# A change to a kernel

A Trainium2 kernel in raw Bass. Each change is traced through the code before it is run; then its result is given, and at the end why.

## The inputs

From the reference program:

~~~python
kernel_name = 'mk_vit_tower_postln_d2_tok_img768_r4_590d81'
~~~

The reference program's inputs, by name, type and shape:

~~~text
x: float32 [32, 96, 96, 3]
L0_tok_W_proj: float32 [768, 192]
L0_tok_b_proj: float32 [192]
L0_tok_cls_token: float32 [1, 1, 192]
L0_tok_pos_embedding: float32 [37, 192]
L0_attn_U_Q: float32 [96, 192]
L0_attn_V_Q: float32 [192, 96]
L0_attn_U_K: float32 [96, 192]
L0_attn_V_K: float32 [192, 96]
L0_attn_U_V: float32 [96, 192]
L0_attn_V_V: float32 [192, 96]
L0_attn_bias_q: float32 [192]
L0_attn_bias_k: float32 [192]
L0_attn_bias_v: float32 [192]
L0_attn_M_U: float32 [16, 64]
L0_attn_M_V: float32 [64, 16]
L0_ffn_slots: float32 [64, 192]
L0_ffn_scale: float32 [64]
L0_ffn_fc1_weight: float32 [64, 192, 768]
L0_ffn_fc1_bias: float32 [64, 768]
L0_ffn_fc2_weight: float32 [64, 768, 192]
L0_ffn_fc2_bias: float32 [64, 192]
L0_ffn_norm_weight: float32 [192]
L1_attn_Wq: float32 [192, 384]
L1_attn_Wk: float32 [192, 384]
L1_attn_Wv: float32 [192, 192]
L1_attn_lambda_p: float32 [12, 1, 1]
L1_attn_Wo: float32 [192, 192]
L1_attn_bo: float32 [192]
L1_ffn_P: float32 [8, 192, 16]
L1_ffn_C: float32 [8, 64, 16]
L1_ffn_W1: float32 [8, 64, 16, 32]
L1_ffn_b1: float32 [8, 64, 32]
L1_ffn_W2: float32 [8, 64, 32, 16]
L1_ffn_b2: float32 [8, 64, 16]
L1_ffn_G1: float32 [128, 64]
L1_ffn_g1b: float32 [64]
L1_ffn_G2: float32 [64, 192]
L1_ffn_g2b: float32 [192]
~~~

## The kernel

This version passes the check below. Parts that the changes do not touch are left out, as marked.

~~~python
from contextlib import ExitStack
import concourse.bass as bass
from concourse import mybir
B, T, D = 32, 37, 192
NPATCH = T - 1
PD = 768
PC = PD // 128
NH, HD = 12, 16
HH = NH // 2
FH = D // 2
R0 = 96
RM = 64
SLOTS = 64
# ... lines 14 to 17 left out
QB = 2 * QP
# ... lines 19 to 24 left out
SEG, SR, SM, SH, SK, SG = 8, 16, 64, 32, 4, 64
CH = SM * SH // 128
TC = 396
TP = 3 * TC
TT = 10
TZ = TT * 128
# ... lines 31 to 34 left out
LOW = -3.0e38
WORK = 12560
def tower(nc, io):
# ... lines 38 to 48 left out
    def nth(step, per, n):
        return step * per + n
# ... lines 51 to 53 left out
    with ExitStack() as ctx:
# ... lines 55 to 62 left out
        KH, ZW = 2 * QB * HH * T, SEG * TP // 2
        W1_WORDS = SEG * SM * SH // 2
        W1_AT = PARTS * 4 * TZ // 2 + ZW + 2 * 128 + 2 * SG + D
        early = sb("early", [128, PC * QB * T + PC * D + KH + 2 * SLOTS * B])
        stream = sb("stream", [128, W1_AT + W1_WORDS])
        def tenant(home, rows, at, shape, dt=f32):
            n = 1
            for x in shape:
                n *= x
            words = n // (2 if dt == bf16 else 1)
            ap = home[0:rows, at:at + words]
            if dt != f32:
                ap = ap.bitcast(dt)
            names = "abcde"[:len(shape)]
            kw = {c: x for c, x in zip(names, shape)}
            return ap.rearrange(f"p ({' '.join(names)}) -> p {' '.join(names)}", **kw)
        class Tenants:
            def __init__(self, home, at=0):
                self.home, self.at = home, at
            def __call__(self, shape, dt=f32):
                ap = tenant(self.home, shape[0], self.at, shape[1:], dt)
                n = 1
                for x in shape[1:]:
                    n *= x
                self.at += n // (2 if dt == bf16 else 1)
                assert self.at <= self.home.shape[1], (self.at, self.home.shape)
                return ap
        patches = tenant(early, 128, 0, [PC, QB, T])
        w_patch = tenant(early, 128, PC * QB * T, [PC, D])
        k_heads0 = tenant(early, FH, PC * QB * T + PC * D, [1, 2, QB, HH, T])
        y_tall = tenant(early, 128, PC * QB * T + PC * D + KH, [SLOTS, B])
        y_short = tenant(early, 128, PC * QB * T + PC * D + KH + SLOTS * B, [SLOTS, B])
        fc1_tall = tenant(stream, 128, 0, [2, GS, HID])
        fc1_short = tenant(stream, 128, 2 * TALL, [2, GS // 2, HID])
        fc1_tall2 = tenant(early, 128, 0, [GS, HID])
        fc1_short2 = tenant(early, 128, TALL, [GS // 2, HID])
        fc2_late2 = tenant(early, 128, TALL + SHORT, [2, GS, D])
        fc2_b2 = tenant(early, GS, TALL + SHORT + 2 * GS * D, [D])
        pair_rows = sb("pair_rows", [128, 2])
        fc2 = tenant(stream, 128, 2 * (TALL + SHORT), [2, HC, GS, D])
        fc1_b = tenant(stream, GS, 2 * (TALL + SHORT + FC2), [2, HID])
        k_heads1 = tenant(stream, FH, 12 * D, [2, 2, QB, HH, T])
        w1s = tenant(stream, ZR, W1_AT, [SEG, SM * SH], bf16)
        late = Tenants(stream)
        w_q1 = late([FH, 2, 2 * D])
        w_k1 = late([FH, 2, 2 * D])
        w_v1 = late([FH, 2, D])
        w_o1 = late([FH, 2, D])
        WIDE, FROM = (384, 384, 416), (0, 384, 768)
        def per_chunk(home, rows, at, shape, dt=f32):
            return [tenant(home, rows, a, shape + [cols], dt) for a, cols in zip(at, WIDE)]
        K1, K1_END = 12 * D, 12 * D + 4 * QB * HH * T
        W2_END = K1 + CH * SEG * 32
        gates = per_chunk(stream, 128, (0, W2_END, 0), [2, 2])
        w2 = tenant(stream, 128, K1, [CH, SEG, 32])
        score_w = tenant(stream, 128, K1_END, [SEG * SM])
        zs = per_chunk(early, ZR, (5440, 7104, 5440), [SEG], bf16)
        ones = tenant(early, ZR, 5440, [2 * (8640 - 5440)], bf16)
# ... lines 121 to 128 left out
        prep = Tenants(early, PC * QB * T + PC * D + KH)
# ... lines 130 to 141 left out
        w = Tenants(middle)
# ... lines 143 to 145 left out
        w = Tenants(middle)
# ... lines 147 to 153 left out
        slot_dir = prep([SLOTS, D])
        slots_t = sb("slots_t", [FH, 2, SLOTS])
        slot_sel = sb("slot_sel", [GS, 128])
        out1_b = sb("out1_b", [SG, 1])
        h1_all = sb("h1_all", [128, PAIRS, D])
        h3_all = h1_all
        combine_all = sb("combine_all", [128, PAIRS, ROWS])
        work = sb("work", [128, WORK])
        w = Tenants(work)
        v_blk = w([128, QB, HH, 2 * (HD + 1)])
        probs = w([128, 2, HH, 2, 64])
        fc2_first2 = tenant(work, 128, 0, [4, GS, D])
        h_in = w([128, QP, D])
        attn = w([128, QP, D])
        attn2 = w([128, 2, D])
        row_max = w([128, 2, NH])
        rsum = w([128, 2, 2, NH])
        stats = w([128, QP, 6])
        mv = w([128, QP, 2])
        rstd = w([128, QP])
        var_e = w([128, QP])
        h_out = w([128, QP, D])
        norms = w([128, 4, QP])
        small = w([128, 6, QP])
        rmx = w([128, 6, QP])
        shared = w.at
        H_STRIDE = 64
        h_t = w([FH, 2, QB, H_STRIDE])
        q_t = w([FH, 2, 2, QB * T])
        sq = attn2
        shifted = w([128, 2, NH, T])
        probs_t = w([128, 2, HH, ROWS])
        tok_t = w([FH, QP, 2, ROWS])
        xn = w([128, QP, D])
        xn_end = w.at
        tok = h_out
        xn_q = [xn, h_in]
        xn_pair = tenant(work, 128, shared + 2 * QB * H_STRIDE + 2 * QT, [QP, 128])
        r = Tenants(stream, 2 * (TALL + SHORT + FC2 + HID))
        cw2 = r([128, QP, SLOTS])
        dw = r([128, QP, T])
        dw2 = r([128, QP, T])
        disp = tenant(work, 128, xn_end, [QP, 2 * SLOTS])
        ce = r([128, QP, SLOTS])
        de = r([128, QP, T])
        cw = sb("cw", [128, QP, 2 * SLOTS])
        w = Tenants(work, shared)
        tall_ring = w([128, 2, GS * B])
        short_ring = w([128, 2, GS * B])
        hidden = w([128, 2, 2, HID // 2])
        hidden_t = w([128, 2, HC, 128])
        y_out = w([128, 2, D])
        moe_end = w.at
        gated = tenant(work, 128, 0, [8, 416])
        act_out = tenant(work, 128, shared, [12, 416])
        out_at = shared + 12 * 416
        out_t = tenant(stream, SG, W2_END + 4 * 384, [TP])
# ... lines 211 to 217 stand in the diff
        gate = w([128, SEG * SM])
        top8_a = w([128, SEG, 8])
        top4_a = w([128, SEG, 8])
        top_e_a = w([128, SEG, SK])
        gate_sum_a = w([128, 2, SEG])
        w = Tenants(early)
        scored_b = w([128, 2, SEG, SM + SK])
        top8_b = w([128, SEG, 8])
        top4_b = w([128, SEG, 8])
        top_e_b = w([128, SEG, SK])
        gate_sum_b = w([128, 2, SEG])
# ... lines 229 to 238 stand in the diff
        comb_r = w([128, QP, ROWS])
        P = ctx.enter_context(nc.psum_tensor("P", [128, 8, 512], f32))
        s_small = sem("s_small_loaded")
        s_psum0 = sem("s_psum_cleared")
        s_prep_pe = sem("s_prep_products")
        s_prep_dve = sem("s_prep_taken")
        s_prep_pool = sem("s_prep_powers")
        s_patches = sem("s_patches_loaded")
        s_wpatch = sem("s_patch_weights_loaded")
        s_emb = sem("s_embedded")
        s_hin = sem("s_h_in_ready")
        s_settled = sem("s_settled_waits")
        s_slot = sem("s_slot_direction_steps")
        s_consts = sem("s_consts_set")
        s_vz = sem("s_v_blk_cleared")
        s_prep_misc = sem("s_prep_weights")
        NORM = "resid stats mv var rstd h_out"
        TURN = "h_turned h_t"
        ATTENTION = ("q_made k_made v_made q_ready k_ready_a k_ready_v v_ready scores row_max shifted probs "
                     "probs_turned probs_t mixed sums normed")
        def layer_sems(p, *names):
            return {n: sem(f"{p}_{n}") for n in " ".join(names).split()}
        L0 = layer_sems("l0", TURN, ATTENTION, NORM)
        s_xw = sem("s_x_weighted")
        s_ms = sem("s_norm_steps")
        s_xn = sem("s_xn")
        s_n2 = sem("s_norm_squares")
        s_xp = sem("s_xn_pairs")
        s_tn = sem("s_tok_norms")
        s_tok = sem("s_tok")
        s_tokp = sem("s_tok_turned")
        s_tokt = sem("s_tok_t")
        s_lt = sem("s_logits_t")
        s_cd = sem("s_routing_steps")
        s_ce = sem("s_routing_exps")
        s_cp = sem("s_combine_turned")
        s_ct = sem("s_combine_t")
        s_dp = sem("s_dispatch_turned")
        s_dt = sem("s_dispatch")
        s_y = sem("s_slot_inputs")
        s_yt = sem("s_slot_inputs_taken")
        SMALL_LOADS = [
            (ident, "ident"), (hmask, "hmask"), (bmask, "bmask"), (rowc, "rowc"), (lam, "lam"),
            (v_q_t, "v_q_t"), (u_q_t, "u_q_t"), (v_k_t, "v_k_t"), (u_k, "u_k"), (v_v_t, "v_v_t"), (u_v, "u_v"),
            (m_u, "m_u"), (m_v, "m_v"), (bias_qk, "bias_qk"), (slots, "slots"), (slot_scale, "slot_scale"),
            (slot_sel, "slot_sel"), (out1_b, "out1_b")]
        SMALL = 16 * len(SMALL_LOADS)
        def pe_turn(pe, L, it, src, ready, per, past=0):
            for j in range(QP):
                pe.wait_ge(ready, nth(it, per, past * per + j + 1))
                for kc in range(2):
                    at = ((j % 2) * 2 + kc) * 128
                    mm = pe.transpose(P[0:FH, 4 + j // 2, at:at + ROWS],
                                      src[0:ROWS, j, kc * FH:(kc + 1) * FH], ident[0:ROWS, 0:ROWS])
                if j % 2:
                    mm.then_inc(L["h_turned"], 1)
        def take_turned(eng, copy, L, it, g, dst):
# ... lines 296 to 326 left out
        def pe_scores(pe, L, it, maps, u, k_heads):
# ... lines 328 to 340 left out
            mm.then_inc(L["scores"], 1)
# ... lines 342 to 365 left out
        def pe_attention(pe, L, it, maps, k_heads, after_first=None, before_turn=None, beside_mix=None,
                         room=None, late=None):
            U = QP * maps
            for k in range(U + 2):
# ... lines 370 to 385 left out
                if late:
                    late(k)
# ... lines 388 to 422 left out
        def dve_softmax(dve, L, it, maps, u):
            src = P[0:ROWS, u % 2, 0:NH * T].rearrange("p (h k) -> p h k", k=T)
            dve.wait_ge(L["scores"], nth(it, QP * maps, u + 1))
# ... lines 426 to 441 left out
        def act_attention(act, L, it, maps, after_first=None, late=None):
            U = QP * maps
            for k in range(U + 1):
# ... lines 445 to 450 left out
                if late:
                    late(k)
        def dve_norm(dve, L, it, maps, u):
# ... lines 454 to 458 left out
            step = nth(it, QP * (2 if maps == 1 else 5), j * (2 if maps == 1 else 5) + 2 * m)
            dve.tensor_scalar(r[:, 0, :], o[:, :, HD], 0.5, None, ALU.max).then_inc(L["sums"], 1)
            dve.wait_ge(L["sums"], step + 1)
            dve.reciprocal(r[:, 1, :], r[:, 0, :]).then_inc(L["sums"], 1)
            dve.wait_ge(L["sums"], step + 2)
            if m:
                dve.tensor_tensor(r[:, 0, :], r[:, 1, :], lam[0:ROWS, :], ALU.mult).then_inc(L["sums"], 1)
                dve.wait_ge(L["sums"], step + 3)
# ... lines 467 to 474 left out
        def dve_attention(dve, L, it, maps, between=None):
# ... lines 476 to 518 left out
        w = Tenants(stream, PARTS * 4 * TZ // 2 + ZW)
# ... lines 520 to 522 left out
        w = Tenants(stream, 12 * D + 4 * QB * HH * T)
        split_in = w([128, 5, 512])
        split_out = tenant(stream, 128, w.at - 384, [PARTS, 512], bf16)
        assert w.at + 384 <= PARTS * 4 * TZ // 2 + ZW
        y_dram = dram("y_dram", [2, SLOTS, PAIRS, D], f32)
        w1_dram = dram("w1_dram", [PARTS, 128, SM * SH], bf16)
        b1_dram = dram("b1_dram", [PARTS, 128, 128], bf16)
        z_dram = dram("z_dram", [PARTS, 128, TP], bf16)
        gate_dram = [dram(f"gate_dram{c}", [SM, 2, 2, 2, cols], f32) for c, cols in enumerate((384, 384, 416))]
# ... lines 532 to 560 left out
        s_z = sem("s_z_made")
# ... lines 562 to 566 left out
        s_zb = sem("s_mlp_padding_set")
        s_gq = sem("s_gates_taken")
        s_gd = sem("s_gate_rows_stored")
        s_sg = [sem(f"s_gates_spread_{u}") for u in range(len(spread_at))]
# ... lines 571 to 576 left out
        s_rp = sem("s_top_marked")
        s_gs = sem("s_gate_steps")
        s_gate = sem("s_gates")
        s_sh = sem("s_scores_shifted")
# ... lines 581 to 599 left out
        def load_third(sp):
            w = io["fc1"][2]
            sp.wait_ge(L0["scores"], QP * QUADS)
# ... lines 603 to 807 left out
        def steps(eng, step):
            step(0, True, False)
            with eng.Fori(1, QUADS - 1) as it:
                step(it, False, False)
            step(QUADS - 1, False, True)
        def l1_pe(pe):
# ... lines 814 to 827 left out
            def room(u):
# ... lines 829 to 833 left out
                elif u in (6, 7):
                    pe.wait_ge(s_gq, u - 5)
            def routing(k):
# ... lines 837 to 841 left out
                elif k in (1, 2, 4):
                    scores(pe, (1, 2, 4).index(k))
                    if k == 2:
                        project_z(pe, 1)
                elif k in (6, 7, 8):
                    turn_gates(pe, k - 6)
            def step(it, first, last):
# ... lines 849 to 862 left out
                else:
                    keep_busy(pe, 5)
                    pe.wait_ge(s_gq, FIRST)
# ... lines 866 to 881 left out
            steps(pe, step)
        def l1_dve(dve):
# ... lines 884 to 890 left out
            def step(it, first, last):
# ... lines 892 to 920 left out
            def last_between(with_bias, x3):
                def pads():
                    x3()
                    dve.memset(z[:, TOK:TZ], 0.0).then_inc(s_zb, 1)
                    dve.wait_ge(s_split, 20)
                    dve.wait_ge(s_split_out, 16 * 5)
                    for u in range(2):
                        dve.memset(scored[u][:, 0, :, SM:SM + SK], LOW).then_inc(s_zb, 1)
                        dve.memset(top4[u][:, :, SK:2 * SK], LOW).then_inc(s_zb, 1)
                    dve.wait_ge(s_zb, 5)
# ... lines 931 to 936 left out
                def fourth():
                    shares(dve, 0)
                    mark(dve, 1, 0, SEG)
                def fifth():
                    select(dve, 0)
                    top(2)
                def sixth():
                    shares(dve, 1)
                    mark(dve, 2, 0, SEG)
                    select(dve, 1)
                def seventh():
                    shares(dve, 2)
                    with_bias()
                    select(dve, 2)
# ... lines 951 to 958 left out
            steps(dve, step)
# ... lines 960 to 964 left out
        def l1_act(act):
            def routing(k):
                if k == 0:
                    take_z(act, 0)
                elif k == 1:
                    take_scores(act, 0)
                elif k == 2:
                    take_scores(act, 1)
                    take_z(act, 1)
                elif k == 3:
                    exps(act, 0)
                elif k == 4:
                    take_scores(act, 2)
                    exps(act, 1)
                elif k == 6:
                    exps(act, 2)
                    take_gates(act, 0)
                elif k in (7, 8):
                    take_gates(act, k - 6)
            def step(it, first, last):
# ... lines 985 to 996 left out
            steps(act, step)
# ... lines 998 to 1006 left out
        def l1_pool(pool):
            def stage(quad):
                pool.tensor_copy(comb_r[:, :, :], combine_all[:, ds(quad * QP, QP), :]).then_inc(s_cr, 1)
            def step(it, first, last):
# ... lines 1011 to 1018 left out
                elif it == 2:
                    split_w1(pool, 4)
                elif it == 3:
# ... lines 1022 to 1026 left out
                    shifted_scores(pool, 0)
                    shifted_scores(pool, 1)
                    scaled(pool, 0)
                    split_z(pool, 1)
                    shifted_scores(pool, 2)
                    scaled(pool, 1)
                    scaled(pool, 2)
# ... lines 1034 to 1042 left out
            for it in range(QUADS):
                step(it, it == 0, it + 1 == QUADS)
# ... lines 1045 to 1071 left out
        def prep_dve(dve):
# ... lines 1073 to 1075 left out
            dve.memset(cw[:, :, :], 0.0).then_inc(s_consts, 1)
# ... lines 1077 to 1124 left out
        def l0_pe(pe):
# ... lines 1126 to 1165 left out
            def turn_weights(q):
# ... lines 1167 to 1173 left out
                for j in range(QP):
                    mm = pe.transpose(P[:, combine_bank(q), j * ROWS:(j + 1) * ROWS], cw[0:ROWS, j, :], ident[0:ROWS, 0:ROWS])
# ... lines 1176 to 1271 left out
        def l0_dve(dve):
# ... lines 1273 to 1283 left out
            def shares(q):
# ... lines 1285 to 1293 left out
            def weights(q):
# ... lines 1295 to 1306 left out
                for e in range(2):
                    r = slice(64 * e, 64 * e + T)
                    dve.tensor_tensor(cw[r, :, e * SLOTS:(e + 1) * SLOTS], ce[r, :, :], spread(rmx[r, 2, :], 2, SLOTS),
# ... lines 1310 to 1353 left out
            for q in range(QUADS):
# ... lines 1355 to 1358 left out
                if q:
                    shares(q - 1)
# ... lines 1361 to 1379 left out
            shares(LAST)
# ... lines 1381 to 1386 left out
        def l0_act(act):
# ... lines 1388 to 1400 left out
            def exps(q):
# ... lines 1402 to 1421 left out
            for q in range(QUADS):
# ... lines 1423 to 1429 left out
                if q:
                    exps(q - 1)
# ... lines 1432 to 1443 left out
            exps(LAST)
            slot_rows(LAST - 1)
            dispatch(LAST)
            combine_rows(LAST)
            slot_rows(LAST)
        def l0_pool(pool):
            for q in range(QUADS):
                settle(pool, L0["mv"], QP * q + QP)
                var = mv[0:ROWS, :, 1]
                pool.tensor_scalar(norms[0:ROWS, 0, :], var, EPS, None, ALU.add).then_inc(s_ms, 1)
                pool.tensor_scalar(norms[0:ROWS, 1, :], var, 1.0 + EPS, EPS * EPS, ALU.mult, ALU.add).then_inc(L0["var"], 1)
                pool.wait_ge(s_ms, 4 * q + 1)
                pool.wait_ge(L0["var"], q + 1)
                pool.tensor_tensor(norms[0:ROWS, 2:4, :], norms[0:ROWS, 0:2, :], spread(negh[0:ROWS, :], 1, 2),
                                   ALU.pow).then_inc(L0["rstd"], 1)
                pool.wait_ge(L0["rstd"], q + 1)
                pool.tensor_tensor(small[0:ROWS, 1, :], norms[0:ROWS, 3, :], norms[0:ROWS, 3, :], ALU.mult).then_inc(s_ms, 1)
                settle(pool, s_n2, QP * q + QP)
                pool.wait_ge(s_ms, 4 * q + 2)
                pool.tensor_tensor(small[0:ROWS, 2, :], small[0:ROWS, 0, :], small[0:ROWS, 1, :], ALU.mult).then_inc(s_ms, 1)
                pool.wait_ge(s_ms, 4 * q + 3)
                pool.tensor_scalar(small[0:ROWS, 3, :], small[0:ROWS, 2, :], TINY, None, ALU.max).then_inc(s_ms, 1)
                pool.wait_ge(s_ms, 4 * q + 4)
                pool.tensor_tensor(small[0:ROWS, 4, :], small[0:ROWS, 3, :], negh[0:ROWS, :], ALU.pow).then_inc(s_tn, 1)
                for j in range(QP):
                    pool.tensor_scalar(h1_all[0:ROWS, q * QP + j, :], attn[0:ROWS, j, :], mv[0:ROWS, j, 0:1],
                                       norms[0:ROWS, 2, j:j + 1], ALU.subtract, ALU.mult).then_inc(L0["h_out"], 1)
                settle(pool, s_xn, QP * q + QP)
                if q:
                    settle(pool, s_y, 2 * q)
                pool.tensor_copy(xn_pair[0:ROWS, :, :].rearrange("p j (r a) -> p j r a", a=2),
                                 spread(xn_q[q % 2][0:ROWS, :, 128:D], 3, 2)).then_inc(s_xp, 1)
        def l0_sync(sp):
            sp.dma_start(w_patch[:, :, :], io["w_patch"]).then_inc(s_wpatch, 16)
            sp.dma_start(patches[:, :, :, :], io["patches"][0]).then_inc(s_patches, 16)
            sp.sem_inc(s_yt, 2)
            sp.sem_inc(LO["h_t"], QP)
            for u in range(2):
                sp.sem_inc(s_yd[u], 32)
            for dst, name in SMALL_LOADS:
                sp.dma_start(dst[:], io[name]).then_inc(s_small, 16)
            moe_sync_first(sp)
            for q in range(1, QUADS):
                sp.wait_ge(s_emb, 2 * q)
                sp.dma_start(patches[:, :, :, :], io["patches"][q]).then_inc(s_patches, 16)
            load_third(sp)
        CHUNKS = [(n * TC, min(TC, TOK - n * TC)) for n in range(3)]
        SPLIT = 12
        GROUP = [(c, sq, hh, i) for c in range(3) for sq in range(2) for hh in range(2) for i in range(CH // 2)]
        NG = len(GROUP) // 3
        UNITS = 3 * NG
        RING = len(spread_at)
        FIRST = 3
        def part_of(c):
            return slice(FROM[c], FROM[c] + WIDE[c])
        def chunk_of(t):
            return min(t // 3, 2)
        def within(t):
            c = chunk_of(t)
# ... lines 1503 to 1522 stand in the diff
            return (4, 6, 4)[t] if t < FIRST else 7 if t in (3, 4, 7, 8) else 6
        def hidden_bank(p):
            return 2 * (p % 3)
        def z_bank(n):
            return (6, 5, 7)[n]
        def columns(t):
            return slice(t * 128, (t + 1) * 128)
        def project_z(pe, n):
            at, cols = CHUNKS[n]
            for kc in range(2):
                mm = pe.matmul(P[:, z_bank(n), 0:cols], z_proj[:, kc, :],
                               x3_t[:, kc, :, :].rearrange("p b t -> p (b t)")[:, at:at + cols],
                               start=(kc == 0), stop=(kc == 1))
            mm.then_inc(s_z, 1)
        def take_z(act, n):
            at, cols = CHUNKS[n]
            act.wait_ge(s_z, n + 1)
            act.copy(z[:, at:at + cols], P[:, z_bank(n), 0:cols]).then_inc(s_zc, 1)
        def split_z(pool, n):
            at, cols = CHUNKS[n]
            zp, left, base = z_parts[n][:, :, 0:cols], z_left[n][:, 0:cols], 4 * n
            pool.wait_ge(s_zc, n + 1)
            if n == 1:
                pool.wait_ge(s_zd, 16)
            pool.tensor_copy(zp[:, 0, :], z[:, at:at + cols]).then_inc(s_zp, 1)
            pool.wait_ge(s_zp, base + 1)
            pool.tensor_tensor(left, z[:, at:at + cols], zp[:, 0, :], ALU.subtract).then_inc(s_zp, 1)
            pool.wait_ge(s_zp, base + 2)
            pool.tensor_copy(zp[:, 1, :], left).then_inc(s_zp, 1)
            pool.wait_ge(s_zp, base + 3)
            pool.tensor_tensor(zp[:, 2, :], left, zp[:, 1, :], ALU.subtract).then_inc(s_zp, 1)
        def scores(pe, t):
            pe.wait_ge(s_zc, 1 if t < 3 else 2 if t == 4 else 3)
            if t in (4, 6, 8):
                pe.wait_ge(s_sr, t)
            elif t in (5, 9):
                pe.wait_ge(s_ac, 1 if t == 5 else 3)
            elif t == 7:
                pe.wait_ge(s_ot, 1)
            if t == TT - 1:
                pe.wait_ge(s_zb, 1)
            pe.matmul(P[:, score_bank(t), :], z[:, columns(t)], score_w[:, :],
                      start=True, stop=True).then_inc(s_sc, 1)
        def turn_gates(pe, t):
            pe.wait_ge(s_gate, t + 1)
            if t in (3, 5, 7):
                pe.wait_ge(s_sr, t + 2)
            elif t in (4, 6, 8):
                pe.wait_ge(s_gq, t)
            for sg in range(4):
                mm = pe.transpose(P[:, gate_bank(t), sg * 128:(sg + 1) * 128],
                                  gate[:, sg * 128:(sg + 1) * 128], ident[:, :])
# ... lines 1575 to 1583 stand in the diff
            u = kit(t)
            act.wait_ge(s_te, t + 1)
            act.activation(top_e[u][:, :, :], top_e[u][:, :, :], ACT.Exp).then_inc(s_ge, 1)
            act.wait_ge(s_sh, t + 1)
            act.activation(gate_e[u][:, :], gate_e[u][:, :], ACT.Exp).then_inc(s_ge, 1)
        def take_gates(act, t):
            act.wait_ge(s_gt, t + 1)
            if t == 6:
                act.wait_ge(s_gd, 32 * 3)
                act.wait_ge(s_u2, NG // 2 + 1)
            act.copy(gates[chunk_of(t)][:, :, :, within(t)],
                     P[:, gate_bank(t), :].rearrange("p (a b t) -> p a b t", a=2, b=2)[:, :, :, 0:width(t)]).then_inc(s_gq, 1)
        def largest(dve, t, a, b):
# ... lines 1597 to 1604 stand in the diff
                mx.then_inc(s_mx, 1)
        def four(dve, t):
            u = kit(t)
            dve.wait_ge(s_mx, t + 1)
            dve.tensor_copy(top4[u][:, :, 0:SK], top8[u][:, :, 0:SK]).then_inc(s_t4, 1)
        def mark(dve, t, a, b):
            u = kit(t)
            if a == 0:
                dve.wait_ge(s_t4, t + 1)
            for s in range(a, b):
                rp = dve.match_replace(scored[u][:, 1, s, :], top4[u][:, s, :], scored[u][:, 0, s, :], LOW)
            if b == SEG:
                rp.then_inc(s_rp, 1)
        def shares(dve, t):
            u = kit(t)
            dve.wait_ge(s_ge, 2 * t + 1)
            dve.tensor_reduce(gate_sum[u][:, 0, :], top_e[u][:, :, :], AX, ALU.add).then_inc(s_gs, 1)
            dve.wait_ge(s_gs, 2 * t + 1)
            dve.reciprocal(gate_sum[u][:, 1, :], gate_sum[u][:, 0, :]).then_inc(s_gs, 1)
        def select(dve, t):
            u = kit(t)
            dve.wait_ge(s_gn, t + 1)
            dve.wait_ge(s_rp, t + 1)
            if t:
                dve.wait_ge(s_gt, t)
            dve.scalar_tensor_tensor(gate[:, :].rearrange("p (s m) -> p s m", m=SM), scored[u][:, 1, :, 0:SM], LOW,
                                     gate_e[u][:, :].rearrange("p (s m) -> p s m", m=SM),
                                     ALU.is_equal, ALU.mult).then_inc(s_gate, 1)
# ... lines 1633 to 1640 stand in the diff
                               top8[u][:, :, 0:1].to_broadcast([128, SEG, SM]), ALU.subtract).then_inc(s_sh, 1)
        def scaled(pool, t):
            u = kit(t)
            pool.wait_ge(s_gs, 2 * t + 2)
            pool.wait_ge(s_ge, 2 * t + 2)
            pool.tensor_tensor(gate_e[u][:, :].rearrange("p (s m) -> p s m", m=SM),
                               gate_e[u][:, :].rearrange("p (s m) -> p s m", m=SM),
                               spread(gate_sum[u][:, 1, :], 2, SM), ALU.mult).then_inc(s_gn, 1)
        def mlp_sync(sp):
            zv = z_dram.rearrange("n (s r) t -> n r s t", r=SR)
            def store_z(n):
                at, cols = CHUNKS[n]
                sp.wait_ge(s_zp, 4 * n + 4)
                sp.dma_start(z_dram.rearrange("n p t -> p n t")[:, :, at:at + cols],
                             z_parts[n][:, :, 0:cols]).then_inc(s_zd, 16)
            def stack_z(c):
                sp.wait_ge(s_zd, 16 * (c + 1))
                for k, part in enumerate((0, 1, 2, 0, 1, 0)):
                    sp.dma_start(zs[c][SR * k:SR * (k + 1), :, :], zv[part][:, :, part_of(c)]).then_inc(s_zs, 16)
            def store_gates(t):
                sp.wait_ge(s_gq, t + 1)
                c = chunk_of(t)
                for k in range(2):
                    dst = gate_dram[c].rearrange("m a b k t -> k m (a b) t")[k]
                    sp.dma_start(dst[:, :, within(t)], gates[c][SM * k:SM * (k + 1), :, :, within(t)].rearrange(
                        "p a b t -> p (a b) t")).then_inc(s_gd, 16)
            def load_spread(g):
                c, sq, hh, i = GROUP[g]
                if g % NG == 0:
                    sp.wait_ge(s_gd, 32 * (3, 6, TT)[c])
                if HOME[g] in HOME[:g]:
# ... lines 1672 to 1679 stand in the diff
            store_z(0)
            stack_z(0)
            store_z(1)
            stack_z(1)
            sp.wait_ge(L1["scores"], 2 * QP * QUADS)
            sp.dma_start(w2[:, :, :, :].rearrange("p c s k -> p (c s k)"),
                         io["w2"].rearrange("(e r) c s k -> r e (c s k)", r=SH)).then_inc(s_w1s, 16)
            for t in range(FIRST):
                store_gates(t)
            for g in range(3 * NG):
                if g == 14:
                    store_z(2)
                if g == NG + 5:
# ... lines 1693 to 1699 stand in the diff
            eng.wait_ge(LO["h_turned"], 2 * (QUADS - 1) + half + 1)
            src = P[0:FH, 7, :].rearrange("p (j k e r) -> p j k e r", j=2, k=2, e=2)
            for j in range(2):
                b = (QUADS - 1) * QB + 4 * half + 2 * j
                copy(x3_t[:, :, b:b + 2, :], src[:, j, :, :, 0:T]).then_inc(LO["h_t"], 1)
        def mlp_pe(pe):
            def turn_last(half):
                for j in (2 * half, 2 * half + 1):
                    pe.wait_ge(LO["h_out"], QP * (QUADS - 1) + j + 1)
                    if half:
                        pe.wait_ge(LO["h_t"], QP * QUADS + 2)
                    for kc in range(2):
                        at = ((j % 2) * 2 + kc) * 128
                        mm = pe.transpose(P[0:FH, 7, at:at + ROWS], h_out[0:ROWS, j, kc * FH:(kc + 1) * FH],
                                          ident[0:ROWS, 0:ROWS])
                mm.then_inc(LO["h_turned"], 1)
            def hidden_pair(p):
                g, x = p // 2, p % 2
                c, sq, hh, i = GROUP[g]
                if g % NG == 0 and x == 0:
                    pe.wait_ge(s_zs, 16 * 6 * (c + 1))
                if p == 2:
                    pe.wait_ge(LO["resid"], QP * QUADS)
                if p >= 3:
                    pe.wait_ge(s_ua, p - 2)
                for j in range(2):
                    seg = 4 * sq + 2 * x + j
                    mm = pe.matmul(P[:, hidden_bank(p) + j, 0:WIDE[c]],
                                   w1s[:, seg, (hh * (CH // 2) + i) * 128:(hh * (CH // 2) + i + 1) * 128],
                                   zs[c][:, seg, :], start=True, stop=True)
                mm.then_inc(s_u1, 1)
            def last_bias(c, sq):
                if c:
                    pe.wait_ge(s_ac, 2 * c - 1 + sq)
                    if sq:
                        pe.wait_ge(s_ot, c)
                if 2 * c + sq in (1, 2, 3, 4):
                    pe.wait_ge(s_gq, (5, 7, 9, 10)[2 * c + sq - 1])
                for b in range(2):
                    pe.matmul(P[:, 6 + sq, 0:WIDE[c]], b2[:, sq, b, :], gates[c][:, sq, b, :],
                              start=(b == 0), stop=False, skip_group_check=True)
            def expert_out(g):
                c, sq, hh, i = GROUP[g]
                if (hh, i) == (0, 0):
                    last_bias(c, sq)
                pe.wait_ge(s_ug, g + 1)
                for j in range(4):
                    mm = pe.matmul(P[32 * j:32 * j + 32, 6 + sq, 0:WIDE[c]], w2[:, hh * (CH // 2) + i, 4 * sq + j, :],
                                   gated[:, 4 * (g % 2) + j, 0:WIDE[c]],
                                   start=False, stop=(hh == 1 and i == CH // 2 - 1), skip_group_check=True)
                mm.then_inc(s_u2, 1)
            def out_hidden(c):
                pe.wait_ge(s_ac, 2 * c + 2)
                for sq in range(2):
                    mm = pe.matmul(P[0:SG, 7, 0:WIDE[c]], out1_w[:, sq, :], mlp_out[:, sq, 0:WIDE[c]], start=(sq == 0), stop=(sq == 1))
                mm.then_inc(s_o1, 1)
            pe.wait_ge(s_w1s, 16 * 10)
            pe.wait_ge(s_set, 1)
            hidden_pair(0)
            hidden_pair(1)
            for g in range(UNITS):
                if g + 1 < UNITS:
                    hidden_pair(2 * g + 2)
                    hidden_pair(2 * g + 3)
# ... lines 1764 to 1774 stand in the diff
                elif g == 3:
                    pe.wait_ge(LO["h_t"], QP + QP * QUADS)
                    project_z(pe, 2)
                if g > NG and g % NG == 3:
                    out_hidden(g // NG - 1)
            expert_out(3 * NG - 1)
            out_hidden(2)
        def mlp_act(act):
            def take_sum(c, sq):
                act.wait_ge(s_u2, c * NG + (sq + 1) * (NG // 2))
                if c == 0 and sq == 0:
                    act.wait_ge(s_zd, 16 * 3)
                act.copy(mlp_out[:, sq, 0:WIDE[c]], P[:, 6 + sq, 0:WIDE[c]]).then_inc(s_ac, 1)
            def out_rows(c):
                act.wait_ge(s_o1, c + 1)
                act.activation(out_t[:, part_of(c)], P[0:SG, 7, 0:WIDE[c]], ACT.Gelu_apprx_tanh,
                               bias=out1_b[:, 0:1]).then_inc(s_ot, 1)
            for p in range(6 * NG):
                g = p // 2
                act.wait_ge(s_u1, p + 1)
                if g >= 3:
                    act.wait_ge(s_ug, g - 2)
                cols = WIDE[g // NG]
                act.activation(act_out[:, 2 * (p % 6):2 * (p % 6) + 2, 0:cols], P[:, hidden_bank(p):hidden_bank(p) + 2, 0:cols],
                               ACT.Gelu_apprx_tanh).then_inc(s_ua, 1)
                if p == 4:
                    take_last(act, act.copy, 0)
                if p == 8:
                    take_z(act, 2)
                if p % (2 * NG) == NG + 4:
                    take_sum(g // NG, 0)
                if g > NG and p % (2 * NG) == 4:
# ... lines 1807 to 1820 stand in the diff
        def mlp_dve(dve):
            def gate_unit(g):
                cols = WIDE[g // NG]
                dve.wait_ge(s_ua, 2 * g + 2)
                dve.wait_ge(s_sg[HOME[g]], landed(g))
                if g >= 2:
                    dve.wait_ge(s_u2, g - 1)
                at = 4 * (g % 2)
                dve.tensor_tensor(gated[:, at:at + 4, 0:cols], act_out[:, 4 * (g % 3):4 * (g % 3) + 4, 0:cols], spread_gates(g),
                                  ALU.mult).then_inc(s_ug, 1)
            for p in range(6 * NG):
                g, x = p // 2, p % 2
                if x == 0:
                    gate_unit(g)
                if p == 1:
# ... lines 1836 to 1865 stand in the diff
                if q == 0:
                    pe.wait_ge(s_ot, 3)
                if q >= 2:
                    pe.wait_ge(LO["resid"], QP * (QUADS + q - 1))
                for j in range(QP):
                    for e in range(2):
                        b = q * QB + 2 * j + e
                        mm = pe.matmul(P[64 * e:64 * e + T, 2 + 2 * (q % 2) + j // 2, (j % 2) * D:(j % 2 + 1) * D],
                                       out_t[:, b * T:(b + 1) * T], out2_w[:, :], start=True, stop=True,
                                       skip_group_check=True)
                    if j % 2:
                        mm.then_inc(s_o2, 1)
        def last_dve(dve):
            def residual(q):
                if q >= 2:
                    dve.wait_ge(LO["h_out"], QP * (QUADS + q - 1))
                for g in range(2):
                    dve.wait_ge(s_o2, 2 * q + g + 1)
                    dve.tensor_tensor(summed[q % 2][0:ROWS, 2 * g:2 * g + 2, :],
                                      P[0:ROWS, 2 + 2 * (q % 2) + g, 0:2 * D].rearrange("p (j d) -> p j d", j=2),
                                      h3_all[0:ROWS, q * QP + 2 * g:q * QP + 2 * g + 2, :], ALU.add).then_inc(LO["resid"], 2)
            dve.wait_ge(s_h3, QUADS)
            residual(0)
            ln_moments(dve, LO, QUADS, summed[0])
            for q in range(QUADS):
                if q + 1 < QUADS:
                    residual(q + 1)
                if q >= 2:
                    dve.wait_ge(s_out[q % 2], 64 * (q // 2))
                ln_scale(dve, LO, QUADS + q, summed[q % 2], normed[q % 2])
                if q + 1 < QUADS:
                    ln_moments(dve, LO, QUADS + q + 1, summed[(q + 1) % 2])
        def last_pool(pool):
            for q in range(QUADS):
                pool_rstd(pool, LO, QUADS + q)
        def last_sync(sp):
            out = io["out"].rearrange("(q j e) t d -> q e t j d", j=QP, e=2)
            for q in range(QUADS):
                sp.wait_ge(LO["h_out"], QP * (QUADS + q + 1))
                for e in range(2):
                    for a, b in ((0, 32), (32, T)):
                        sp.dma_start(out[q, e, a:b], normed[q % 2][64 * e + a:64 * e + b, :, :]).then_inc(s_out[q % 2], 16)
            for u in range(2):
                sp.wait_ge(s_out[u], 64 * (QUADS // 2))
        block = ctx.enter_context(nc.Block())
        @block.sync
        def _(sp):
            l0_sync(sp)
            moe_sync(sp)
            split_sync(sp)
            mlp_sync(sp)
            last_sync(sp)
        @block.tensor
        def _(pe):
            pe.wait_ge(s_wpatch, 16)
            pe.wait_ge(s_psum0, 1)
# ... lines 1922 to 1950 left out
def layout(x, np, **w):
    f = np.float32
    W = {k: np.asarray(v) for k, v in w.items()}
# ... lines 1954 to 2002 left out
    d["w1"] = np.ascontiguousarray(W["L1_ffn_W1"].transpose(0, 2, 1, 3).reshape(SEG * SR, SM * SH))
    d["b1"] = W["L1_ffn_b1"].reshape(128, 128)
    b2 = np.zeros((4, 2, SM, 4, 32), f)
# ... lines 2006 to 2012 left out
    sc = np.zeros((SEG, SR, SEG, SM), f)
    for s in range(SEG):
        sc[s, :, s] = W["L1_ffn_C"][s].T
    d["score_w"] = sc.reshape(128, SEG * SM)
    sel = np.zeros((PARTS, 32, SM // 8, 4, SH), f)
# ... lines 2018 to 2026 left out
def kernel(**inputs):
# ... lines 2028 to 2033 left out
    for name, a in layout(np=_np, **inputs).items():
# ... lines 2035 to 2041 left out
~~~

## The check

Each version is built for the chip and then run in the instruction-level simulator with its race detector on. The run must end, and the outputs must be finite and agree with the reference within bounds. A version can fail by a data race, a semaphore race, a deadlock, NaN or inf, wrong values, a read of memory that it has not written, or a refusal by the build. The simulator fills memory that was never written with NaN and refuses most reads of bytes that still belong to an earlier tile.

## Change 1, to the kernel above

~~~diff
--- before.py
+++ after.py
@@ -211,7 +211,7 @@
         mlp_out = tenant(work, 128, out_at, [2, 416])
         w = Tenants(work, shared + 2 * QB * H_STRIDE + 4 * QT + 2 * NH * T + 2 * HH * ROWS + 2 * QP * ROWS)
         gate_e_b = w([128, SEG * SM])
-        spread_at = ((early, 0), (early, 1664), (early, 8640), (work, 3328), (early, 3328))
+        spread_at = ((early, 0), (early, 1664), (early, 8640), (work, 3328))
         z = tenant(combine_all[:, :, :].rearrange("p a b -> p (a b)"), 128, 0, [TZ])
         w = Tenants(stream, K1_END + SEG * SM)
         scored_a = w([128, 2, SEG, SM + SK])
@@ -229,10 +229,18 @@
         z_parts, z_left = w([128, PARTS, TC], bf16), w([128, TC])
         w = Tenants(work, out_at)
         z_parts, z_left = [z_parts, z_parts, w([128, PARTS, TC], bf16)], [z_left, z_left, w([128, TC])]
-        scored = [scored_a, scored_b]
-        gate_e = [tenant(cw[:, :, :].rearrange("p j s -> p (j s)"), 128, 0, [SEG * SM]), gate_e_b]
-        top8, top4 = [top8_a, top8_b], [top4_a, top4_b]
-        top_e, gate_sum = [top_e_a, top_e_b], [gate_sum_a, gate_sum_b]
+        w = Tenants(early, 3328)
+        scored_c = w([128, 2, SEG, SM + SK])
+        top8_c = w([128, SEG, 8])
+        top4_c = w([128, SEG, 8])
+        top_e_c = w([128, SEG, SK])
+        gate_sum_c = w([128, 2, SEG])
+        gate_e_c = w([128, SEG * SM])
+        assert w.at <= 5440
+        scored = [scored_a, scored_b, scored_c]
+        gate_e = [tenant(cw[:, :, :].rearrange("p j s -> p (j s)"), 128, 0, [SEG * SM]), gate_e_b, gate_e_c]
+        top8, top4 = [top8_a, top8_b, top8_c], [top4_a, top4_b, top4_c]
+        top_e, gate_sum = [top_e_a, top_e_b, top_e_c], [gate_sum_a, gate_sum_b, gate_sum_c]
         w = Tenants(early)
         y2 = w([128, PAIRS, D])
         x3_t = w([FH, 2, B, T])
@@ -1503,20 +1511,25 @@
             return slice(128 * (t - 3 * c), min(128 * (t - 3 * c + 1), WIDE[c]))
         def width(t):
             return within(t).stop - within(t).start
-        CYCLE = (0, 4, 1, 2, 3)
-        HOME = [g if g < 4 else CYCLE[(g - 4) % RING] for g in range(UNITS)]
+        HOME = [g % RING for g in range(UNITS)]
         def spread_gates(g):
             home, at = spread_at[HOME[g]]
             return tenant(home, 128, at, [4, WIDE[g // NG]])
         def landed(g):
             return 16 * HOME[:g + 1].count(HOME[g])
-        BEGINS = {3: 10, 4: 18, 5: NG + 5, 6: NG + 14, 7: 2 * NG + 9, 8: 2 * NG + 18, 9: 3 * NG + 5}
-        def beside(pair, at):
-            for t, begin in BEGINS.items():
-                if pair == begin + at:
-                    return t
+        BEGINS = {3: 10, 5: NG + 5, 7: 2 * NG + 9, 9: 3 * NG + 5}
+        STEPS = ("scores", "take", "top_a", "top_b", "mark_a", "mark_b", "exps", "shares", "select", "turn", "gates")
+        TIMES = (dict(zip(STEPS, (0, 2, 3, 4, 7, 8, 10, 11, 13, 14, 17))),
+                 dict(zip(STEPS, (3, 4, 5, 6, 9, 10, 10, 12, 15, 16, 19))))
+        def due(t, step):
+            late = (t - FIRST) % 2
+            return BEGINS[t - late] + TIMES[late][step]
+        def beside(pair, step):
+            return [t for t in range(FIRST, TT) if due(t, step) == pair]
         def kit(t):
-            return t % 2 if t < FIRST else 0
+            return t % 2 if t < FIRST else 2 * ((t - FIRST) % 2)
+        def past(t):
+            return len([x for x in range(t) if kit(x) == kit(t)]) and max(x for x in range(t) if kit(x) == kit(t)) + 1
         def score_bank(t):
             return (7, 4, 4)[t] if t < FIRST else gate_bank(t)
         def gate_bank(t):
@@ -1575,9 +1588,9 @@
             mm.then_inc(s_gt, 1)
         def take_scores(act, t):
             act.wait_ge(s_sc, t + 1)
-            if t >= 2:
-                act.wait_ge(s_rp, 1 if t == 2 else t)
-                act.wait_ge(s_sh, 1 if t == 2 else t)
+            if past(t):
+                act.wait_ge(s_rp, past(t))
+                act.wait_ge(s_sh, past(t))
             act.copy(scored[kit(t)][:, 0, :, 0:SM],
                      P[:, score_bank(t), :].rearrange("p (s m) -> p s m", m=SM)).then_inc(s_sr, 1)
         def exps(act, t):
@@ -1597,8 +1610,8 @@
             u = kit(t)
             if a == 0:
                 dve.wait_ge(s_sr, t + 1)
-                if t >= 2:
-                    dve.wait_ge(s_sh, 1 if t == 2 else t)
+                if past(t):
+                    dve.wait_ge(s_sh, past(t))
             for s in range(a, b):
                 mx = dve.max(top8[u][:, s, :], scored[u][:, 0, s, 0:SM])
             if b == SEG:
@@ -1633,8 +1646,8 @@
         def shifted_scores(pool, t):
             u = kit(t)
             pool.wait_ge(s_mx, t + 1)
-            if t >= 2:
-                pool.wait_ge(s_gate, 1 if t == 2 else t)
+            if past(t):
+                pool.wait_ge(s_gate, past(t))
             pool.tensor_tensor(top_e[u][:, :, :], top8[u][:, :, 0:SK], top8[u][:, :, 0:1].to_broadcast([128, SEG, SK]),
                                ALU.subtract).then_inc(s_te, 1)
             pool.tensor_tensor(gate_e[u][:, :].rearrange("p (s m) -> p s m", m=SM), scored[u][:, 0, :, 0:SM],
@@ -1672,8 +1685,6 @@
                     sp.wait_ge(s_ug, max(x for x in range(g) if HOME[x] == HOME[g]) + 1)
                 elif HOME[g] == 3:
                     sp.wait_ge(LO["h_out"], QP * QUADS)
-                elif HOME[g] == 4:
-                    sp.wait_ge(s_z, 3)
                 row = 32 * hh + 4 * i
                 src = gate_dram[c][row:row + 4, sq].rearrange("r b k t -> r (b k t)")
                 sp.dma_start(spread_gates(g).rearrange("p j t -> p (j t)"), spread(src, 0, SH)).then_inc(s_sg[HOME[g]], 16)
@@ -1693,7 +1704,7 @@
                     sp.wait_ge(s_u1, 2 * NG)
                     stack_z(2)
                 for t in range(FIRST, TT):
-                    if g == (BEGINS[t] + 16) // 2 + RING + 1:
+                    if g == due(t, "gates") // 2 + RING + 1:
                         store_gates(t)
                 load_spread(g)
         def take_last(eng, copy, half):
@@ -1764,11 +1775,9 @@
                 if g:
                     expert_out(g - 1)
                 for x in range(2):
-                    t = beside(2 * g + x, 0)
-                    if t:
+                    for t in beside(2 * g + x, "scores"):
                         scores(pe, t)
-                    t = beside(2 * g + x, 12)
-                    if t:
+                    for t in beside(2 * g + x, "turn"):
                         turn_gates(pe, t)
                 if g in (1, 2):
                     turn_last(g - 1)
@@ -1807,14 +1816,11 @@
                     take_sum(g // NG - 1, 1)
                 if g > NG and p % (2 * NG) == 8:
                     out_rows(g // NG - 1)
-                t = beside(p, 2)
-                if t:
+                for t in beside(p, "take"):
                     take_scores(act, t)
-                t = beside(p, 8)
-                if t:
+                for t in beside(p, "exps"):
                     exps(act, t)
-                t = beside(p, 15)
-                if t:
+                for t in beside(p, "gates"):
                     take_gates(act, t)
             take_sum(2, 1)
             out_rows(2)
@@ -1836,30 +1842,31 @@
                     ln_scale(dve, LO, QUADS - 1, attn, h_out)
                 if p == 5:
                     take_last(dve, dve.tensor_copy, 1)
-                t = beside(p, 3)
-                if t:
+                if p == 9:
+                    dve.wait_ge(s_z, 3)
+                    dve.memset(scored[2][:, 0, :, SM:SM + SK], LOW).then_inc(s_zb, 1)
+                    dve.memset(top4[2][:, :, SK:2 * SK], LOW).then_inc(s_zb, 1)
+                    dve.wait_ge(s_zb, 7)
+                for t in beside(p, "top_a"):
                     largest(dve, t, 0, 4)
-                t = beside(p, 4)
-                if t:
+                for t in beside(p, "top_b"):
                     largest(dve, t, 4, SEG)
                     four(dve, t)
-                t = beside(p, 6)
-                if t:
+                for t in beside(p, "mark_a"):
                     mark(dve, t, 0, 4)
-                t = beside(p, 7)
-                if t:
+                for t in beside(p, "mark_b"):
                     mark(dve, t, 4, SEG)
-                t = beside(p, 9)
-                if t:
+                for t in beside(p, "shares"):
                     shares(dve, t)
-                t = beside(p, 11)
-                if t:
+                for t in beside(p, "select"):
                     select(dve, t)
         def mlp_pool(pool):
             split_z(pool, 2)
-            for t in range(FIRST, TT):
-                shifted_scores(pool, t)
-                scaled(pool, t)
+            for pair in ((3, 4), (5, 6), (7, 8), (9,)):
+                for t in pair:
+                    shifted_scores(pool, t)
+                for t in pair:
+                    scaled(pool, t)
         summed, normed = (attn, xn), (h_out, h_in)
         def last_pe(pe):
             for q in range(QUADS):
~~~

### Trace

1. The hunks in order.
- `spread_at` loses `(early, 3328)`: RING goes from 5 to 4, and `s_sg` has 4 semaphores.
- A third kit (`scored_c`, `top8_c`, `top4_c`, `top_e_c`, `gate_sum_c`, `gate_e_c`) is placed in `early` from word 3328.
- `HOME[g] = g % 4`; `BEGINS` keeps tiles 3, 5, 7, 9; `due`, `beside`, `kit` and `past` are new or redefined.
- `take_scores`, `largest`, `shifted_scores`: waits on `s_rp`, `s_sh`, `s_gate` use `past(t)`.
- `load_spread` drops the `s_z` wait; `store_gates(t)` moves to `due(t, "gates") // 2 + RING + 1`.
- PE, ACT and DVE loops use the new table; DVE adds two memsets on `s_zb` at p = 9.
- `mlp_pool` runs tiles in pairs.

2. Numbers. CH = 16, GROUP has 96 entries, NG = 32. BEGINS = {3: 10, 5: 37, 7: 73, 9: 101}.
- Tile 3: scores 10, take 12, top 13/14, mark 17/18, exps 20, shares 21, select 23, turn 24, gates 27.
- Tile 4: scores 13, take 14, top 15/16, mark 19/20, exps 20, shares 22, select 25, turn 26, gates 29.
- Tile 5: scores 37, take 39, turn 51, gates 54. Tile 6: scores 40, take 41, turn 53, gates 56.
- Tile 7: 73, 75, turn 87, gates 90. Tile 8: 76, 77, turn 89, gates 92. Tile 9: 101, 103, turn 115, gates 118.
- kit for t = 0..9: 0, 1, 0, 0, 2, 0, 2, 0, 2, 0. past: 0, 0, 1, 3, 0, 4, 5, 6, 7, 8.

3. Space. The third kit takes 1088 + 64 + 64 + 32 + 16 + 512 = 1776 words, ending at 5104, under 5440, so the assert holds and `zs[0]` is untouched. Slot `(early, 1664)` ends at 1664 + 4·416 = 3328, just below it.

4. Who held 3328..5104 before? `y2` and `x3_t` start from `Tenants(early)`; PAIRS·D = 16·192 = 3072 and `x3_t` takes 2·32·37 = 2368 words, so 3072..5440. Its last printed reader is `project_z(pe, 2)`, which raises `s_z` to 3. The memsets follow `dve.wait_ge(s_z, 3)`. `take_scores(act, 4)` at p = 14 follows `take_z(act, 2)` at p = 8 with `act.wait_ge(s_z, 3)`. Pool's writes of kit 2 wait on `s_mx` from DVE. Both paths close.

5. Padding of kit 2: `scored[2][:, 0, :, SM:SM + SK]` and `top4[2][:, :, SK:2 * SK]` are set at p = 9, and `dve.wait_ge(s_zb, 7)` (5 + 2 increments, all DVE, in order) precedes `mark(dve, 4, ...)`. `select` reads `scored[u][:, 1]`, written by `mark`. `pe.wait_ge(s_zb, 1)` keeps its meaning. No unwritten read.

6. Kit reuse. For t = 6, `take_scores` waits `s_rp` ≥ 5 and `s_sh` ≥ 5, tile 4's `mark` and shift; `shifted_scores` waits `s_gate` ≥ 5, tile 4's `select`. For t = 5 the value 4 names tile 3. For t = 2 and 3 the values 1 and 3 equal the old ones. Counts stay in tile order on each engine: exps at p = 20 runs 3 then 4, Pool increments `s_te`, `s_sh`, `s_gn` as 3, 4. `gate` is guarded by `dve.wait_ge(s_gt, t)`.

7. PSUM banks. `gate_bank`: 7 for tiles 3, 4, 7, 8; 6 for 5, 6, 9; scores use the same bank. Two tiles now interleave in one bank.
- Bank 7: scores 3, take 3, scores 4 (`s_sr` ≥ 4), take 4, turn 3 (`s_sr` ≥ 5), gates 3, turn 4 (`s_gq` ≥ 4), gates 4, then `last_bias(0, 1)` with `s_gq` ≥ 5. The wait `pe.wait_ge(s_sr, t + 2)` names the later tile's take, which closes the new overlap.
- Bank 6: scores 5 waits `s_ac` ≥ 1, scores 6 `s_sr` ≥ 6, turn 5 `s_sr` ≥ 7, turn 6 `s_gq` ≥ 6, `last_bias(1, 0)` `s_gq` ≥ 7.
- Tile 7 waits `s_ot` ≥ 1 (`out_rows(0)` at p = 72); tile 9 waits `s_ac` ≥ 3 (`take_sum(1, 0)` at p = 100).

8. Cycle test between PE and ACT. At trip g, PE issues `hidden_pair` up to 2g + 3 before its beside steps, and ACT at p needs `hidden_pair(p)`.
- scores 4 (g = 6) needs take 3 at ACT p = 12; issued pairs reach 15.
- turn 4 at pair 26 (g = 13) needs `take_gates(3)` at ACT p = 27; pairs reach 29. ACT's `s_ug` ≥ 11 needs `gate_unit(10)`, which needs `expert_out(8)`, already issued.
- turn 4 needs select 4 at DVE p = 25, after `gate_unit(12)`: ACT p = 25 and `s_u2` ≥ 11. Met.
- turn 6 at pair 53 (g = 26) needs ACT p = 54; pairs reach 55, and turn 5 was at g = 25. Tile 8 repeats this at 89/90.
- `take_gates(act, 6)` at p = 56 waits `s_u2` ≥ 17, long met, and `s_gd` ≥ 96 from the three early stores.
- scores 7 at g = 36 needs ACT p = 72, which needs `out_hidden(0)` at g = 35. Met.

9. Cycle test between DVE and Pool. Pool runs shifted 3, shifted 4, scaled 3, scaled 4. shifted 4 needs `s_mx` ≥ 5 (DVE p = 16) and no `s_gate`; scaled 3 needs shares 3 (p = 21), which needs exps 3 (ACT p = 20), which needs shifted 3. ACT's exps 4 at p = 20 needs DVE p = 16 only. shifted 6 needs select 4, long done. The chain is acyclic.

10. SP queue, ring of 4. `load_spread(g)` waits `s_ug` ≥ g − 3; `landed(g)` = 16·(g // 4 + 1), one DMA in flight per semaphore. Stores fall at g = 18, 19, 32, 33, 50, 51, 64 for t = 3..9.
- `load_spread(32)` waits `s_gd` ≥ 192, six stores; store 5 is issued at g = 32 before it, and store 6 only after, so the count is unambiguous. `load_spread(64)` waits 320; store 9 precedes it.
- store 5 needs ACT p = 54, needing `gate_unit(24)`; loads to 31 are issued. store 3 at g = 18 needs ACT p = 27. Met.
- `s_gd` ≥ 96 at ACT: could later increments meet it? `load_spread(0)` has SP wait for 96 before any later store is issued.
- `store_z(2)` at g = 14: `take_sum(0, 0)` at p = 36 waits on it; load 13 needs only `gate_unit(9)`, and `split_z(pool, 2)` needs ACT p = 8. `stack_z(2)` at g = 37 waits `s_u1` ≥ 64, issued at PE g = 30.

11. `gates` reuse. `gates[2]` shares words with `gates[0]`; take 6 waits for the stores and `s_u2` ≥ 17, past `last_bias(0, 1)`. `last_bias(1, 0)` reads `gates[1]` after `s_gq` ≥ 7, `last_bias(2, 0)` after 10 (ACT p = 118, PE g = 65). Slot reuse across chunks is still guarded by the `s_ug` wait. First loads of slots 0 to 2 are as before; the line under the `L1["scores"]` wait precedes them, and select 2 timing is unchanged.

12. Weighing. No certain fault was found. The riskiest new access is `turn_gates(pe, 3)` writing bank 7 while tile 4's scores may be read; `pe.wait_ge(s_sr, t + 2)` closes it. The memsets over `x3_t` are closed by `dve.wait_ge(s_z, 3)`. The forecast is a pass.

Verdict before the run: it passes the check (chance of passing: 80 in 100).

### Result

The version passed the check. It also gave the right result on a Trainium2 chip.

## Why change 1 passed

A near version failed with a semaphore race:

~~~text
SemaphoreRace: SP (I-406) waits for semaphore $223 s_gate_rows_stored >= 192, which can be met by SP (I-398) (incremented it to 176), SP (I-399) (incremented it to 192) and also by SP (I-403) (incremented it to 208), SP (I-404) (incremented it to 224): on hardware the wait may pass after either.
~~~

From that version to this one:

~~~diff
--- before.py
+++ after.py
@@ -1520,6 +1520,6 @@
         BEGINS = {3: 10, 5: NG + 5, 7: 2 * NG + 9, 9: 3 * NG + 5}
         STEPS = ("scores", "take", "top_a", "top_b", "mark_a", "mark_b", "exps", "shares", "select", "turn", "gates")
-        TIMES = (dict(zip(STEPS, (0, 2, 3, 4, 7, 8, 10, 11, 12, 13, 16))),
-                 dict(zip(STEPS, (3, 4, 5, 6, 9, 10, 10, 13, 14, 15, 18))))
+        TIMES = (dict(zip(STEPS, (0, 2, 3, 4, 7, 8, 10, 11, 13, 14, 17))),
+                 dict(zip(STEPS, (3, 4, 5, 6, 9, 10, 10, 12, 15, 16, 19))))
         def due(t, step):
             late = (t - FIRST) % 2
~~~

The tightest place is `sp.wait_ge(s_gd, 32 * (3, 6, TT)[c])` in `load_spread`. At g = 32 it waits for 192, meaning tiles 0 to 5 are stored. All stores share `s_gd`, so at this wait the count is sound only if SP has issued no later store before it. The Trainium skill, page "DMA: Bandwidth & Descriptors", states that with two DMAs in flight on one semaphore the later one's completions can fill the earlier one's count.

The order comes from the code: `if g == due(t, "gates") // 2 + RING + 1` runs before `load_spread(g)`. With `TIMES` ending in 17 and 19, tile 5 is stored at g = 54 // 2 + 5 = 32 and tile 6 at 56 // 2 + 5 = 33, after the wait. At g = 64 all ten stores are required.

The near version has 16 and 18: tile 5 at 53 // 2 + 5 = 31, tile 6 at 55 // 2 + 5 = 32, ahead of the wait. The message matches: I-406 waits for 192, I-398 and I-399 reach 176 and 192, and I-403 and I-404, by that count tile 6's two DMAs, reach 208 and 224. The load could then read `gate_dram[1]` before tile 5 had landed; on a chip this is not run.

The trace in hindsight. Step 10 decided it: it placed the stores at g = 18, 19, 32, 33, 50, 51, 64 and saw that "store 6 only after" the wait for 192. Step 12 named bank 7 as the riskiest access; the near version shows that the `s_gd` count also hung on one trip of g. Step 4 guessed PAIRS = 16, which is not printed, to place `x3_t`. Step 11 closed the first slot loads partly on "as before". The run with the race detector settles both doubts for the check.

To carry over. When a schedule table moves DMAs that share one completion semaphore, compute the trip of each and check that at every wait on it no DMA beyond the awaited count has been issued, unless waits, its own or passed on from another engine, already order the engine that issues it after that count; a shift of one step can cross an integer division.
